# A change to a kernel

A Trainium2 kernel in raw Bass. Each change is traced through the code before it is run; then its result is given, and at the end why.

## The inputs

From the reference program:

~~~python
kernel_name = 'mk_decoder_postln_d2_seqx_r8_f597c8'
~~~

The reference program's inputs, by name, type and shape:

~~~text
x: float32 [32, 128, 128]
ctx_1024: float32 [32, 128, 128]
L0_attn_Wq: float32 [128, 2048]
L0_attn_Wk: float32 [128, 2048]
L0_attn_Wv: float32 [128, 2048]
L0_attn_Wo: float32 [2048, 128]
L0_attn_omega: float32 [16, 32]
L0_attn_mu_raw: float32 [16]
L0_attn_sigma_raw: float32 [16]
L0_attn_eta_raw: float32 [16]
L0_attn_gamma_raw: float32 [16]
L0_attn_tau: float32 [16]
L0_attn_nu_raw: float32 [16]
L0_xattn_igate_w: float32 [8, 384]
L0_xattn_igate_b: float32 [8]
L0_xattn_fgate_w: float32 [8, 384]
L0_xattn_fgate_b: float32 [8]
L0_xattn_ln_scale: float32 [128]
L0_ffn_gate_w: float32 [128, 8]
L0_ffn_gate_b: float32 [8]
L0_ffn_sh_w1: float32 [128, 512]
L0_ffn_sh_b1: float32 [512]
L0_ffn_sh_w2: float32 [512, 128]
L0_ffn_sh_b2: float32 [128]
L0_ffn_ew1: float32 [8, 128, 512]
L0_ffn_eb1: float32 [8, 512]
L0_ffn_ew2: float32 [8, 512, 128]
L0_ffn_eb2: float32 [8, 128]
L1_attn_Wqt: float32 [128, 32]
L1_attn_Wkt: float32 [128, 32]
L1_attn_Wqs: float32 [128, 96]
L1_attn_Wks: float32 [128, 96]
L1_attn_Wv: float32 [128, 128]
L1_attn_Wout: float32 [128, 128]
L1_attn_bout: float32 [128]
L1_attn_w_sigma: float32 [1]
L1_xattn_W: float32 [128, 256]
L1_xattn_b: float32 [128]
L1_ffn_gate_w: float32 [8, 128]
L1_ffn_lb_bias: float32 [8]
L1_ffn_expert_gate_w: float32 [8, 64, 128]
L1_ffn_expert_up_w: float32 [8, 64, 128]
L1_ffn_expert_down_w: float32 [8, 128, 64]
L1_ffn_shared_gate_w: float32 [128, 128]
L1_ffn_shared_up_w: float32 [128, 128]
L1_ffn_shared_down_w: float32 [128, 128]
~~~

## The kernel

This version passes the check below. Parts that the changes do not touch are left out, as marked.

~~~python
import math
from contextlib import ExitStack
import concourse.bass as bass
from concourse import mybir
B, N, D = 32, 128, 128
GB = 4
G = B // GB
W = GB * N
H0, DH0 = 16, 64
H1, DH1 = 8, 16
E0, I0 = 8, 512
CH = I0 // 128
TOPK = 2
BLOCKS = TOPK * GB + E0 - 1
LOAD = (BLOCKS + GB - 1) // GB
UNITS = 2 + BLOCKS
UPS, GELUS, DOWNS = CH + BLOCKS, CH + BLOCKS * CH, UNITS
RING = 5
# ... lines 19 to 21 left out
E1, I1 = 8, 64
PAIRS = E1 * I1 // 128
BLK = PAIRS + 1
NEG = -1.0e30
LNS = 3
def tally(g, ahead, per, k):
    return g * per + (ahead * per + k)
def decoder(nc, a, out, x5_scratch, x5T_scratch, x_sorted, y_sorted):
# ... lines 30 to 33 left out
    X = mybir.AxisListType.X
    with ExitStack() as ctx:
        def sb(name, *shape, dtype=fp32):
            return ctx.enter_context(nc.sbuf_tensor(name, list(shape), dtype))
        def sem(name):
            return ctx.enter_context(nc.semaphore(name))
        bank = [ctx.enter_context(nc.psum_tensor(f"bank{i}", [128, W], fp32)) for i in range(8)]
        def rows(ap, d=D):
            return ap[:, 0:GB * d].rearrange("p (b d) -> p b d", b=GB)
        work = sb("work", 128, 24 * W)
        wk = [work[:, i * W:(i + 1) * W] for i in range(24)]
        streamed = ("x_row", "x_T", "ctx_row", "ctx_T", "w_routed")
        phase2 = ("w_g1", "w_u1", "w_d1", "sel2")
# ... lines 47 to 54 left out
        ident, dist, mask_ij, mask_ji, tramp, cols = (res[k] for k in
                                                      ("ident", "dist", "mask_ij", "mask_ji", "tramp", "cols"))
        sgn, top_rows, low_rows, ones_col = (cols[:, i:i + 1] for i in range(4))
# ... lines 58 to 60 left out
        rank = cols[:, 32:40]
        block_no = cols[0:1, 72:72 + BLOCKS]
        before, ones_sq = res["before"], res["ones_sq"]
# ... lines 64 to 66 left out
        x5T_all, x5_all = (table_space[:, i * G * W:(i + 1) * G * W].rearrange("p (g n) -> p g n", g=G)
                           for i in range(2))
        late, at = {}, 2 * G * W
# ... lines 70 to 84 left out
        act_row = [sb(f"act_row{i}", 128, GB, D) for i in range(2)]
        act_T, seq_T = sb("act_T", 128, W), sb("seq_T", 128, W)
        row_x = sb("row_x", 128, GB, D)
        resid_x, resid_a = rows(wk[13]), rows(wk[22])
        hid = [sb(f"hid{c}", 128, W)[:] for c in range(CH)]
        moe_bias, acc = sb("moe_bias", 128, GB, D), sb("acc", 128, GB, D)
        tok = sb("tok", 128, GB, D)
        w_ring = [sb(f"w_ring{i}", 128, 2 * I0 + CH) for i in range(RING)]
# ... lines 93 to 104 left out
        norm_x, norm_t = Norm("norm_x"), Norm("norm_t")
# ... lines 106 to 120 left out
        slot_id = sb("slot_id", 128, TOPK * GB, dtype=u32)
        nblk, blk_end, blk_base = (sb(n, 128, E0) for n in ("nblk", "blk_end", "blk_base"))
        past, owner_f = sb("past", 1, BLOCKS, E0), sb("owner_f", 1, BLOCKS)
        owner = sb("owner", 1, BLOCKS, dtype=i32)
        v2 = work[:, 18 * W:22 * W].rearrange("p (b h w) -> p b h w", b=GB, h=H2)
        max2 = sb("max2", 128, GB, SLOTS, QUADS)
        m2_parts = [m_parts, sb("m2_parts", 72, W, dtype=bf16)]
        q2, k2, ctx2, rden2 = wk[0], [wk[1], wk[2], wk[3], wk[16]], hid[1], wk[17]
        with_bout, with_xb = hid[2], hid[3]
# ... lines 130 to 138 stand in the diff
        loaded, loaded_first, tables, par_a, par_v = (sem(n) for n in (
            "loaded", "loaded_first", "tables", "par_a", "par_v"))
        in_x, in_ctx = sem("in_x"), sem("in_ctx")
        chain_v, chain_a = sem("chain_v"), sem("chain_a")
        q_proj, k_proj, v_proj = sem("q_proj"), sem("k_proj"), sem("v_proj")
        q_parts, k_parts, qk_rot = sem("q_parts"), sem("k_parts"), sem("qk_rot")
        squares, norms, norms_sb, diag_done = sem("squares"), sem("norms"), sem("norms_sb"), sem("diag_done")
        norm_sums, norm_sums_sb = sem("norm_sums"), sem("norm_sums_sb")
        v_sb, score, maha, log_done = sem("v_sb"), sem("score"), sem("maha"), sem("log_done")
        logits, exped, prob, prob_T, prob_T_sb = (sem(n) for n in
                                                  ("logits", "exped", "prob", "prob_T", "prob_T_sb"))
        fold, fold_sb, sums_inv, head_out = (sem(n) for n in ("fold", "fold_sb", "sums_inv", "head_out"))
        x_tr, x_T_sb, t_tr, t_T_sb = (sem(n) for n in ("x_tr", "x_T_sb", "t_tr", "t_T_sb"))
        attn_out, ctx_read, v2_clear = sem("attn_out"), sem("ctx_read"), sem("v2_clear")
        half_down = sem("half_down")
        gates, gate_v, gate_a, gate_rows, gate_T, gate_aT, gate_eM = (sem(n) for n in (
            "gates", "gate_v", "gate_a", "gate_rows", "gate_T", "gate_aT", "gate_eM"))
        gate_max, gate_tot = sem("gate_max"), sem("gate_tot")
        mx_bc, arg_done, dmat, ctx_masked, qk1, c_done, num = (sem(n) for n in (
            "mx_bc", "arg_done", "dmat", "ctx_masked", "qk1", "c_done", "num"))
        rt_logit, rt_v, rt_a, rt_w, rt_wT, rt_wT_sb, xb_done = (sem(n) for n in (
            "rt_logit", "rt_v", "rt_a", "rt_w", "rt_wT", "rt_wT_sb", "xb_done"))
        up, gelu, down, moe_acc = sem("up"), sem("gelu"), sem("down"), sem("moe_acc")
        rt_picked, ranks, rank_read, slots_in, owners_in = (sem(n) for n in (
            "rt_picked", "ranks", "rank_read", "slots_in", "owners_in"))
        cleared, scattered, gathered, y_out = sem("cleared"), sem("scattered"), sem("gathered"), sem("y_out")
        w_in, x_in, y_stored = ([sem(f"{n}{i}") for i in range(k)] for n, k in
                                (("w_in", RING), ("x_in", 2), ("y_stored", 2)))
        quad_tr, quad_T = sem("quad_tr"), sem("quad_T")
        qkv2, q2_sb, v2_sb, k2_masked, s2, mx2, mx2_T, mx2_sb, sT2, p2, o2 = (sem(n) for n in (
            "qkv2", "q2_sb", "v2_sb", "k2_masked", "s2", "mx2", "mx2_T", "mx2_sb", "sT2", "p2", "o2"))
# ... lines 170 to 178 stand in the diff
        block = ctx.enter_context(nc.Block())
        DRAIN = H0 + 1
        IN_SLOT = ((), (), (0,), (1, 2), (3, 4), (5, 6))
        def quad_blocks(q):
# ... lines 183 to 188 stand in the diff
        def _(sp):
            for name in for_tables:
                sp.dma_start(res[name][:], a[name]).then_inc(loaded_first, 16)
            for name in rest:
                sp.dma_start(res[name][:], a[name]).then_inc(loaded, 16)
            sp.sem_inc(stored, 16)
            sp.sem_inc(out_done, 16)
            def group_of(name, g, ahead=0):
                return a[name][bass.ds(g + ahead, 1)].rearrange("g p n -> (g p) n")
            def load_context(g, ahead=0):
                sp.dma_start(ctx_T[:], group_of("ctx_T", g, ahead)).then_inc(in_ctx, 16)
                sp.dma_start(wk[23][:], group_of("ctx_row", g, ahead)).then_inc(in_ctx, 16)
            def quad_rows(scratch, q):
                return scratch[GB * q * N:(GB * q + quad_blocks(q)) * N].rearrange("(i p) d -> p i d", p=N)
            def store_tail(g, d):
                sp.wait_ge(t_T_sb, tally(g, d, LNS, LNS))
                sp.dma_start(x5_scratch[bass.ds(g + d, 1)].rearrange("g p n -> (g p) n"),
                             act_row[0][:].rearrange("p b d -> p (b d)")).then_inc(stored, 16)
                sp.dma_start(x5T_scratch[bass.ds(g + d, 1)].rearrange("g p n -> (g p) n"),
                             seq_T[:]).then_inc(stored, 16)
            def load_weights(j, freed=None):
                e = sp.value_load(owner[0:1, j:j + 1], min_val=0, max_val=E0 - 1)
                if freed is not None:
                    sp.wait_ge(half_down, freed)
                sp.dma_start(w_ring[j % RING][:], a["w_routed"][bass.ds(e, 1)].rearrange("e p n -> (e p) n")
# ... lines 214 to 226 stand in the diff
                        sp.wait_ge(quad_tr, g * LOAD + j // GB + 1)
                        load_rows(j // GB + 2)
                    if j + RING < BLOCKS:
                        load_weights(j + RING, g * DOWNS + 3 + j)
                    q = j // GB
                    if j == GB * q + quad_blocks(q) - 1:
                        sp.wait_ge(y_out, g * BLOCKS + j + 1)
                        sp.dma_start(quad_rows(y_sorted, q), y_quad[q % 2][:, 0:quad_blocks(q)]
                                     ).then_inc(y_stored[q % 2], 16)
            sp.wait_ge(tables, 1)
            load_context(0)
            for q in range(LOAD):
                sp.dma_start(quad_rows(x_sorted, q), tok[:, 0:quad_blocks(q)]).then_inc(cleared, 16)
            sp.wait_ge(ctx_read, 1)
            load_context(1)
            first_blocks(0)
            blocks(0)
            for g in range(1, G - 1):
                sp.wait_ge(ctx_read, g + 1)
                load_context(g, 1)
                store_tail(g, -1)
# ... lines 248 to 265 stand in the diff
                             act_row[0][:]).then_inc(out_done, 16)
            sp.wait_ge(out_done, 16 * G + 16)
        @block.vector
        def _(dve):
            v = nc.vector
            count = [0]
            def link(ins):
                count[0] += 1
                ins.then_inc(chain_v, 1)
                dve.wait_ge(chain_v, count[0])
            def restart():
                dve.sem_clear(chain_v)
                count[0] = 0
# ... lines 279 to 329 left out
            link(v.scalar_tensor_tensor(turns, red, math.pi / 2, turns, ALU.add, ALU.add))
            v.tensor_scalar(turns, turns, PI, -PI, ALU.min, ALU.max).then_inc(par_v, 1)
            link(v.reciprocal(rnu, nu))
            link(v.tensor_scalar(rnu, rnu, -2.0, None, ALU.mult))
# ... lines 334 to 340 stand in the diff
                last = v.scalar_tensor_tensor(wgt[:, h], dec[:, h], rnu[:, h:h + 1], wgt[:, h], ALU.mult, ALU.mult)
            link(last)
            mask_b = mask_ij[:].unsqueeze(1).broadcast_to([128, H0, N])
# ... lines 344 to 350 left out
            def norm_stats(n, src):
                for b in range(GB):
                    last = v.bn_stats(n.st[:, b, :], src[:, b])
                link(last)
                for b in range(GB):
                    last = v.bn_aggr(n.mv[:, b, :], n.st[:, b, :])
                last.then_inc(n.stats, 1)
            def norm_apply(n, g, i, src, dst, per=LNS, ahead=0):
                dve.wait_ge(n.ready, tally(g, ahead, per, i + 1))
                for b in range(GB):
                    last = v.tensor_scalar(dst[:, b], src[:, b], n.mv[:, b, 0:1], n.rstd[:, b:b + 1],
                                           ALU.subtract, ALU.mult)
                last.then_inc(n.out, 1)
            def norm(n, g, i, src, dst, per=LNS, ahead=0):
                norm_stats(n, src)
                norm_apply(n, g, i, src, dst, per, ahead)
            def inverse_root(n):
                half, y, y2 = half_var[:], n.rstd[:], root[:]
# ... lines 369 to 377 left out
            def bc(m):
                return m.unsqueeze(2).broadcast_to([128, m.shape[1], 8])
            def top2(p, oh1, oh2, m1, m2, t, r):
                rk = rank.unsqueeze(1).broadcast_to([128, m1.shape[1], 8])
# ... lines 382 to 391 left out
            half = ((slice(0, DH0), slice(DH0, 128)), (slice(DH0, 128), slice(0, DH0)))
# ... lines 393 to 528 left out
            pr, oh1, oh2, t, ex = (r[:] for r in rt)
            m1, m2, r, ssum, rs = (q[:] for q in r1)
# ... lines 531 to 574 left out
            def add_shared(g):
                dve.wait_ge(half_down, g * DOWNS + 2)
                dve.wait_ge(xb_done, g * 2 + 2)
                v.tensor_tensor(acc[:], rows(bank[6]), moe_bias[:], ALU.add).then_inc(moe_acc, 1)
            def take_rows(q, g):
                dve.wait_ge(quad_tr, g * LOAD + q + 1)
                if q >= 2:
                    dve.wait_ge(up, g * UPS + CH + GB * (q - 1))
                n = quad_blocks(q) * N
                v.tensor_copy(xT_quad[q % 2][:, 0:n], bank[5][:, 0:n]).then_inc(quad_T, 1)
            def take_block(i, g):
                dve.wait_ge(half_down, g * DOWNS + 3 + i)
                q = i // GB
                if q >= 2 and i % GB == 0:
                    dve.wait_ge(y_stored[q % 2], g * (LOAD // 2 * 16) + q // 2 * 16)
                v.tensor_copy(y_quad[q % 2][:, i % GB], rows(bank[y_bank(i)])[:, i % GB]).then_inc(y_out, 1)
# ... lines 591 to 598 left out
            def heads_and_experts(g, d, heads, experts, tail):
# ... lines 600 to 650 left out
                if experts:
                    take_block(9, g)
                    take_rows(3, g)
                    take_block(10, g)
                if heads:
                    gates_columns(g, d)
                if experts:
                    for i in range(11, BLOCKS):
                        take_block(i, g)
# ... lines 660 to 666 stand in the diff
                    rest_of = rden2[0:8, :]
                    dve.wait_ge(mx2_T, g * 2 + i + 1)
                    link(v.tensor_copy(P[0:8, :], bank[7][0:8, :]))
# ... lines 670 to 672 left out
                for n in range(SLOTS):
                    dve.wait_ge(s2, g * SLOTS + n + 1)
                    for r in range(QUADS):
                        v.tensor_reduce(max2[:, :, n, r], rows(ring2[(4 * n + r) % 6]), X, ALU.max).then_inc(mx2, 1)
# ... lines 677 to 692 left out
            def centre_of(n, g, i, d):
                dve.wait_ge(n.ready, tally(g, d, LNS, i + 1))
                v.scalar_tensor_tensor(centre[:], n.mv[:, :, 0], -1.0, n.rstd[:], ALU.mult, ALU.mult).then_inc(centred, 1)
            def tail_out(g, d):
                dve.wait_ge(y2, tally(g, d, 1, 1))
                norm_stats(norm_t, rows(bank[2]))
            def tail_mix(g, d):
                dve.wait_ge(y3, tally(g, d, 1, 1))
                norm_stats(norm_t, rows(bank[6]))
            def tail_logits(g, d):
                dve.wait_ge(rl_logit, tally(g, d, 1, 1))
                v.tensor_tensor(logit1[:, bass.ds(g + d, 1)].rearrange("p g b e -> p (g b) e"),
                                bank[7][:, 0:GB * E1].rearrange("p (b e) -> p b e", b=GB),
                                res["lb_bias"][:].unsqueeze(1).broadcast_to([128, GB, E1]),
                                ALU.add).then_inc(rl_v, 1)
# ... lines 708 to 714 left out
            restart()
            heads_and_experts(0, 1, True, True, False)
            xattn(0, 1)
            attn1(0, True)
            for g in range(1, G - 1):
                restart()
# ... lines 721 to 728 stand in the diff
            tail_out(G - 1, 0)
            centre_of(norm_t, G - 1, 1, 0)
            tail_mix(G - 1, 0)
# ... lines 732 to 801 stand in the diff
            def link(ins):
                count[0] += 1
                ins.then_inc(chain_a, 1)
                act.wait_ge(chain_a, count[0])
            def restart():
                act.sem_clear(chain_a)
                count[0] = 0
            def fn(o, i, f, **k):
                return nc.scalar.activation(o, i, f, **k)
# ... lines 811 to 815 left out
            fn(p_sig[:], par[:, 80:97], ACT.Exp, scale=-1.0).then_inc(par_a, 1)
            act.wait_ge(par_v, 2)
            link(fn(dec_inv[:], dec[:], ACT.Exp, scale=-1.0))
            fn(dec[:], dec[:], ACT.Exp).then_inc(par_a, 1)
            act.wait_ge(par_v, 3)
            link(fn(bias_t[:], bias_t[:], ACT.Ln))
            fn(wgt[:], bias_t[:], ACT.Exp, scale=-1.0).then_inc(par_a, 1)
# ... lines 823 to 826 left out
            act.preload_act_table_set("natural_log_exp_and_others")
            for c in range(4):
                act.wait_ge(fold, c + 1)
                fn(vo[:, 4 * c:4 * c + 4].rearrange("p h d -> p (h d)"), bank[c][:], ACT.Copy).then_inc(fold_sb, 1)
            def norm(n, g, i, per=LNS, ahead=0):
# ... lines 832 to 839 stand in the diff
                              scale=norm_t.rstd[:, b:b + 1])
                last.then_inc(norm_t.out, 1)
            def t_to_T(g, i, src_bank, d=0):
                act.wait_ge(t_tr, tally(g, d, LNS, i + 1))
                fn(seq_T[:], src_bank[:], ACT.Copy).then_inc(t_T_sb, 1)
# ... lines 845 to 916 left out
            def gelus(j, g, last=False):
# ... lines 918 to 930 left out
            def heads_and_experts(g, d, heads, experts, tail):
# ... lines 932 to 966 left out
            def attn1(g, more):
# ... lines 968 to 978 left out
                for n in range(SLOTS):
# ... lines 980 to 982 left out
                    for r in range(QUADS):
                        k = 4 * n + r
                        fn(prob2[k % 8], ring2[(16 + k) % 6][:], ACT.Exp).then_inc(p2, 1)
                act.wait_ge(sums2, g + 1)
                link(fn(rden2, bank[7][:], ACT.Ln))
                fn(rden2, rden2, ACT.Exp, scale=-1.0).then_inc(sums2_inv, 1)
# ... lines 989 to 995 left out
            restart()
            heads_and_experts(0, 1, True, True, False)
            xattn(0, 1)
            attn1(0, True)
            for g in range(1, G - 1):
                restart()
# ... lines 1002 to 1010 stand in the diff
            norm_tail(G - 1, 1, bank[2], act_row[1])
# ... lines 1012 to 1039 stand in the diff
            def load_x(g, ahead=0):
                for name, tile in (("x_T", x_T[:]), ("x_row", x_row[:].rearrange("p b d -> p (b d)"))):
                    q.dma_start(tile, a[name][bass.ds(g + ahead, 1)].rearrange("g p n -> (g p) n")).then_inc(in_x, 16)
            def attn0_slot(s, g, d):
# ... lines 1044 to 1066 left out
            def scatter(g, i):
                q.indirect_dma_start(x_sorted, bass.IndirectOffsetOnAxis(ap=slot_id[:, i:i + 1], axis=0),
                                     tok[:, i % GB], None).then_inc(scattered, 16)
# ... lines 1070 to 1105 left out
            def heads(g, d, with_tail, experts=True):
                for s in range(H0 + 5):
                    if experts and s == 3:
                        pool.wait_ge(slots_in, g + 1)
# ... lines 1110 to 1127 left out
            attn1(0)
            for g in range(1, G - 1):
                heads(g, 1, True)
                pool.wait_ge(attn_out, g + 2)
# ... lines 1132 to 1140 stand in the diff
                gather(G - 1, i)
# ... lines 1142 to 1151 stand in the diff
                return nc.tensor.matmul(o, l, r, start=start, stop=stop, skip_group_check=True)
            def transposes(dst, src, sem_out):
                for b in range(GB):
                    last = nc.tensor.transpose(rows(dst)[:, b], src[:, b], ident[:])
# ... lines 1156 to 1220 left out
            def experts_up(j, g, d, heads):
# ... lines 1222 to 1241 left out
            def experts_down(j, g, d, heads):
# ... lines 1243 to 1268 left out
            def rows_T(q, g, d, heads):
                if q == 0 and heads:
                    pe.wait_ge(logits, tally(g, d, H0, H0))
                if q > 0:
                    pe.wait_ge(quad_T, g * LOAD + q)
                pe.wait_ge(x_in[q % 2], g * (LOAD // 2 * 16) + q // 2 * 16 + 16)
                for b in range(quad_blocks(q)):
                    last = nc.tensor.transpose(rows(bank[5])[:, b], x_quad[q % 2][:, b], ident[:])
                last.then_inc(quad_tr, 1)
# ... lines 1278 to 1289 left out
            def heads_and_experts(g, d, heads, experts, tail):
# ... lines 1291 to 1491 left out
            def tail_out(g, d):
                pe.wait_ge(in_bias, tally(g, d, 2, 1))
                mm(bank[2][:], ident[:], with_bout, stop=False)
                pe.wait_ge(o2_T, tally(g, d, 1, 1))
                for b in range(GB):
                    last = mm(rows(bank[2])[:, b], rows(ctx2)[:, b], res["wout2"][:], start=False)
                last.then_inc(y2, 1)
                pe.wait_ge(ctx_mean, tally(g, d, 1, 1))
                for b in range(GB):
                    mm(rows(bank[6])[:, b], cbc[:, b], res["w2x"][:], start=b == 0, stop=False)
            def tail_mix(g, d):
                pe.wait_ge(norm_t.out, tally(g, d, LNS, 2))
                transposes(bank[7], act_row[1], t_tr)
                pe.wait_ge(t_T_sb, tally(g, d, LNS, 2))
                for b in range(GB):
                    mm(rows(bank[6])[:, b], rows(seq_T)[:, b], res["w1x"][:], start=False, stop=False)
                pe.wait_ge(in_bias, tally(g, d, 2, 2))
                mm(bank[6][:], ident[:], with_xb, start=False).then_inc(y3, 1)
            def tail_T(g, d):
                pe.wait_ge(norm_t.out, tally(g, d, LNS, 3))
                transposes(bank[2], act_row[0], t_tr)
            def tail_logits(g, d):
                pe.wait_ge(t_T_sb, tally(g, d, LNS, 3))
                for b in range(GB):
                    last = mm(bank[7][:, b * E1:b * E1 + E1], rows(seq_T)[:, b], res["gw1"][:], start=b == 0)
                last.then_inc(rl_logit, 1)
# ... lines 1518 to 1525 left out
            heads_and_experts(0, 1, True, True, False)
# ... lines 1527 to 1529 left out
            for g in range(1, G - 1):
                pe.wait_ge(in_x, g * 32 + 64)
                heads_and_experts(g, 1, True, True, True)
# ... lines 1533 to 1592 stand in the diff
    c = np.ascontiguousarray
    def row_groups(x):
        return c(x.reshape(G, GB, N, D).transpose(0, 2, 1, 3).reshape(G, N, W))
    def T_groups(x):
        return c(x.reshape(G, GB, N, D).transpose(0, 3, 1, 2).reshape(G, D, W))
# ... lines 1598 to 1619 left out
    a = dict(
        x_row=pad(row_groups(f["x"])), x_T=pad(T_groups(f["x"])),
        ctx_row=row_groups(f["ctx_1024"]), ctx_T=T_groups(f["ctx_1024"]),
        ident=np.eye(128, dtype=f32),
# ... lines 1624 to 1646 left out
        before=(i[:, None] < i).astype(f32), ones_sq=np.ones((128, 128), f32),
# ... lines 1648 to 1654 left out
        w_g1=c(np.concatenate([f["L1_ffn_expert_gate_w"].reshape(E1 * I1, D), f["L1_ffn_shared_gate_w"]])
               .reshape(BLK, 128, D).transpose(2, 0, 1)),
        w_u1=c(np.concatenate([f["L1_ffn_expert_up_w"].reshape(E1 * I1, D), f["L1_ffn_shared_up_w"]])
               .reshape(BLK, 128, D).transpose(2, 0, 1)),
        w_d1=c(np.concatenate([f["L1_ffn_expert_down_w"].transpose(0, 2, 1).reshape(E1 * I1, D),
                               f["L1_ffn_shared_down_w"].T]).reshape(BLK, 128, D).transpose(1, 0, 2)),
        sel2=c(np.broadcast_to((e[:, None, None] == (2 * np.arange(PAIRS)[:, None] + (i // 64))), (8, PAIRS, 128))
# ... lines 1662 to 1664 left out
def kernel(**inputs):
# ... lines 1666 to 1672 left out
    x5 = nc.dram_tensor("x5_scratch", (G, 128, W), fp32, kind="Internal").ap()
    x5T = nc.dram_tensor("x5T_scratch", (G, 128, W), fp32, kind="Internal").ap()
# ... lines 1675 to 1678 left out
~~~

## The check

Each version is built for the chip and then run in the instruction-level simulator with its race detector on. The run must end, and the outputs must be finite and agree with the reference within bounds. A version can fail by a data race, a semaphore race, a deadlock, NaN or inf, wrong values, a read of memory that it has not written, or a refusal by the build. The simulator fills memory that was never written with NaN and refuses most reads of bytes that still belong to an earlier tile.

## Change 1, to the kernel above

~~~diff
--- before.py
+++ after.py
@@ -130,9 +130,8 @@
         prob2 = [wk[i] for i in (4, 5, 6, 7, 8, 9, 14, 15)]
         ring2 = [bank[i] for i in (3, 4, 5, 0, 1, 2)]
         csum, cbc = sb("csum", 128, GB), rows(wk[11])
-        sel = sb("sel", 128, GB, E1)
-        logit1, sel1 = sb("logit1", 128, G, GB, E1), sb("sel1", 128, G + 1, GB, E1)
-        router_sum = sb("router_sum", 128, 2, E1)
+        logit1, sel1 = sb("logit1", 128, G, GB, E1), sb("sel1", 128, G, GB, E1)
+        router_sum = sb("router_sum", 128, 2, 2, E1)
         wmean = sb("wmean", 8, 4)
         selT, sel2b = sb("selT", 8, W, dtype=bf16), sb("sel2b", 8, PAIRS, 128, dtype=bf16)
         wmean_row = sb("wmean_row", 128, PAIRS)
@@ -170,9 +169,9 @@
         o2_T, y2, y3, ctx_mean = (sem(n) for n in ("o2_T", "y2", "y3", "ctx_mean"))
         sums2, sums2_inv = sem("sums2"), sem("sums2_inv")
         rl_logit, rl_v, rl_a, stored = (sem(n) for n in ("rl_logit", "rl_v", "rl_a", "stored"))
-        sel_here, mean_rows, sum_read = sem("sel_here"), sem("mean_rows"), sem("sum_read")
+        sel_cast, mean_rows, sum_read, scaled = sem("sel_cast"), sem("mean_rows"), sem("sum_read"), sem("scaled")
         in_bias, gate_proj = sem("in_bias"), sem("gate_proj")
-        in2_all = 16 * (len(phase2) + 4)
+        in2_all = 16 * (len(phase2) + 2)
         tot, sums_done, in2, selT_ps, selT_sb = (sem(n) for n in ("tot", "sums_done", "in2", "selT_ps", "selT_sb"))
         gup, silu, h_done, y4, out_done = (sem(n) for n in ("gup", "silu", "h_done", "y4", "out_done"))
         norm_f = Norm("norm_f", norm_t)
@@ -183,6 +182,13 @@
             return min(GB, BLOCKS - GB * q)
         def y_bank(i):
             return 7 if i > 3 and i % 2 == 0 else 6
+        KEPT = 2
+        AHEAD = 2
+        def hidden_tile(g, p):
+            k = g * BLK + p
+            return w_ring[k // 2][:, k % 2 * W:k % 2 * W + W] if g < KEPT else wk[2 + p][:]
+        def silu_tile(g, p):
+            return wk[(10, 12)[p % 2]] if g < KEPT else wk[p % 2]
         def prob_T_bank(h):
             return 6 if h < H0 - 5 else (h - (H0 - 5)) % 2
         @block.sync
@@ -214,13 +220,22 @@
                              ).then_inc(w_in[j % RING], 16)
             def load_rows(q):
                 sp.dma_start(x_quad[q % 2][:, 0:quad_blocks(q)], quad_rows(x_sorted, q)).then_inc(x_in[q % 2], 16)
+            def keep_tail(g):
+                sp.wait_ge(t_T_sb, g * LNS + LNS)
+                sp.dma_start(x5T_all[:, g], seq_T[:]).then_inc(stored, 16)
+                sp.dma_start(x5_all[:, g], act_row[0][:].rearrange("p b d -> p (b d)")).then_inc(stored, 16)
             def first_blocks(g):
+                if g == G - 1:
+                    sp.wait_ge(owners_in, g + 1)
+                    for j in range(RING):
+                        load_weights(j)
                 sp.wait_ge(scattered, g * (TOPK * GB * 16) + TOPK * GB * 16)
                 sp.wait_ge(owners_in, g + 1)
                 load_rows(0)
                 load_rows(1)
-                for j in range(RING):
-                    load_weights(j)
+                if g < G - 1:
+                    for j in range(RING):
+                        load_weights(j)
             def blocks(g):
                 for j in range(BLOCKS):
                     if j % GB == 0 and j // GB + 2 < LOAD:
@@ -248,18 +263,16 @@
                 first_blocks(g)
                 blocks(g)
             g = G - 1
-            store_tail(g, -1)
-            first_blocks(g)
             sp.wait_ge(attn_out, G)
             for name in phase2:
                 sp.dma_start(late[name], a[name]).then_inc(in2, 16)
-            sp.wait_ge(stored, 32 * g + 16)
-            sp.dma_start(x5T_all[:, 0:g], x5T_scratch[0:g].rearrange("g p n -> p g n")).then_inc(in2, 16)
-            sp.dma_start(x5_all[:, 0:g], x5_scratch[0:g].rearrange("g p n -> p g n")).then_inc(in2, 16)
+            sp.wait_ge(stored, 32 * (g - 1) + 16)
+            sp.dma_start(x5T_all[:, 0:g - 1], x5T_scratch[0:g - 1].rearrange("g p n -> p g n")).then_inc(in2, 16)
+            sp.dma_start(x5_all[:, 0:g - 1], x5_scratch[0:g - 1].rearrange("g p n -> p g n")).then_inc(in2, 16)
+            first_blocks(g)
+            keep_tail(g - 1)
             blocks(g)
-            sp.wait_ge(t_T_sb, g * LNS + LNS)
-            sp.dma_start(x5T_all[:, g], seq_T[:]).then_inc(in2, 16)
-            sp.dma_start(x5_all[:, g], act_row[0][:].rearrange("p b d -> p (b d)")).then_inc(in2, 16)
+            keep_tail(g)
             for g in range(0, G):
                 sp.wait_ge(norm_f.out, g + 2)
                 sp.dma_start(out[bass.ds(g, 1)].rearrange("g b t d -> t (g b) d"),
@@ -334,7 +347,6 @@
             v.memset(v1[:], 1.0)
             v.memset(m_parts[:], 0.0)
             v.memset(m2_parts[1][:], 0.0)
-            v.memset(sel1[:, G], 0.0)
             v.memset(tok[:], 0.0)
             dve.wait_ge(par_a, 4)
             for h in range(H0):
@@ -660,7 +672,10 @@
             def experts_norm(g):
                 combine(g)
                 dve.wait_ge(stored, g * 32 + 16)
-                norm(norm_t, g, 0, acc, act_row[0])
+                norm_stats(norm_t, acc)
+                dve.wait_ge(norm_t.stats, g * LNS + 1)
+                inverse_root(norm_t)
+                norm_apply(norm_t, g, 0, acc, act_row[0])
             def attn1(g, more):
                 def split_max(i):
                     P = m2_parts[i]
@@ -721,8 +736,76 @@
                 heads_and_experts(g, 1, True, True, True)
                 xattn(g, 1)
                 attn1(g, True)
+            def choose(step, lo, k):
+                n = k * GB
+                ex, pr, oh1, oh2, t = (work[:, i * B * E1:i * B * E1 + n * E1].rearrange("p (b e) -> p b e", b=n)
+                                       for i in range(5))
+                m1, m2, r, ssum, rs = (wk[6][:, i * B:i * B + n] for i in range(5))
+                rk = rank.unsqueeze(1).broadcast_to([128, n, E1])
+                def best(p, oh, m):
+                    link(v.tensor_reduce(m, p, X, ALU.max))
+                    link(v.tensor_tensor(oh, p, bc(m), ALU.is_equal))
+                    link(v.tensor_tensor(oh, oh, rk, ALU.mult))
+                    link(v.tensor_reduce(r, oh, X, ALU.max))
+                    link(v.tensor_tensor(oh, rk, bc(r), ALU.is_equal))
+                if step == 0:
+                    dve.wait_ge(rl_a, 2 if lo else 1)
+                    link(v.tensor_scalar(ex, ex, 1.0, None, ALU.add))
+                    link(v.reciprocal(pr, ex))
+                if step == 1:
+                    best(pr, oh1, m1)
+                    link(v.scalar_tensor_tensor(t, oh1, -4.0, pr, ALU.mult, ALU.add))
+                if step == 2:
+                    best(t, oh2, m2)
+                if step == 3:
+                    link(v.tensor_tensor(ssum, m1, m2, ALU.add))
+                    link(v.tensor_scalar(ssum, ssum, 1.0e-8, None, ALU.add))
+                    link(v.reciprocal(rs, ssum))
+                    link(v.tensor_tensor(sel1[:, lo:lo + k].rearrange("p g b e -> p (g b) e"), oh1, oh2, ALU.add))
+                    link(v.tensor_tensor(oh1, oh1, bc(m1), ALU.mult))
+                if step == 4:
+                    link(v.tensor_tensor(oh2, oh2, bc(m2), ALU.mult))
+                    link(v.tensor_tensor(oh1, oh1, oh2, ALU.add))
+                    link(v.tensor_tensor(oh1, oh1, bc(rs), ALU.mult))
+                    part = router_sum[:, 1 if lo else 0]
+                    v.tensor_reduce(part[:, 0], sel1[:, lo:lo + k].rearrange("p g b e -> p e (g b)"), X, ALU.add)
+                    v.tensor_reduce(part[:, 1], oh1.rearrange("p b e -> p e b"), X, ALU.add).then_inc(sums_done, 1)
+            def hidden1(p, g):
+                n = g * BLK + p + 1
+                dve.wait_ge(silu, n)
+                dve.wait_ge(gup, n)
+                h, act_of = hidden_tile(g, p), silu_tile(g, p)
+                if p < PAIRS:
+                    link(v.tensor_tensor(h, bank[2 + p % 2][:], act_of[:], ALU.mult))
+                    v.tensor_tensor(h, bank[4 + p % 2][:], h, ALU.mult).then_inc(h_done, 1)
+                else:
+                    v.tensor_tensor(h, bank[2 + p % 2][:], act_of[:], ALU.mult).then_inc(h_done, 1)
+            def last_experts(g):
+                for i in (1, 2):
+                    if i == 1:
+                        tail_out(g, -1)
+                    else:
+                        tail_mix(g, -1)
+                    dve.wait_ge(norm_t.stats, tally(g, -1, LNS, i + 1))
+                    inverse_root(norm_t)
+                    centre_of(norm_t, g, i, -1)
+                tail_logits(g, -1)
+                take_rows(0, g)
+                add_shared(g)
+                for i in range(BLOCKS):
+                    take_block(i, g)
+                    if i in (1, 5, 9):
+                        take_rows(i // GB + 1, g)
+                    if i in (3, 5, 7, 9, 11):
+                        choose((i - 3) // 2, 0, G - 1)
+                dve.wait_ge(in2, in2_all)
+                v.tensor_copy(sel2b[:], late["sel2"]).then_inc(sel_cast, 1)
+                for p in range(BLK):
+                    hidden1(p, 0)
+                for p in range(AHEAD):
+                    hidden1(p, 1)
             restart()
-            heads_and_experts(G - 1, 1, False, True, True)
+            last_experts(G - 1)
             experts_norm(G - 1)
             scale_q2(G - 1)
             attn1(G - 1, False)
@@ -732,70 +815,54 @@
             centre_of(norm_t, G - 1, 2, 0)
             tail_logits(G - 1, 0)
             restart()
-            dve.wait_ge(rl_a, 1)
-            half_tiles = [work[:, i * B * E1:(i + 1) * B * E1].rearrange("p (b e) -> p b e", b=B) for i in range(5)]
-            ex, pr, oh1, oh2, t = half_tiles
-            m1, m2, r, ssum, rs = (wk[5][:, i * B:(i + 1) * B] for i in range(5))
-            link(v.tensor_scalar(ex, ex, 1.0, None, ALU.add))
-            link(v.reciprocal(pr, ex))
-            top2(pr, oh1, oh2, m1, m2, t, r)
-            link(v.tensor_tensor(ssum, m1, m2, ALU.add))
-            link(v.tensor_scalar(ssum, ssum, 1.0e-8, None, ALU.add))
-            link(v.reciprocal(rs, ssum))
-            link(v.tensor_tensor(sel1[:, 0:G].rearrange("p g b e -> p (g b) e"), oh1, oh2, ALU.add))
-            link(v.tensor_tensor(oh1, oh1, bc(m1), ALU.mult))
-            link(v.tensor_tensor(oh2, oh2, bc(m2), ALU.mult))
-            link(v.tensor_tensor(oh1, oh1, oh2, ALU.add))
-            link(v.tensor_tensor(oh1, oh1, bc(rs), ALU.mult))
-            v.tensor_reduce(router_sum[:, 0], sel1[:, 0:G].rearrange("p g b e -> p e (g b)"), X, ALU.add)
-            v.tensor_reduce(router_sum[:, 1], oh1.rearrange("p b e -> p e b"), X, ALU.add).then_inc(sums_done, 1)
-            restart()
+            for step in range(5):
+                choose(step, G - 1, 1)
+            for p in range(AHEAD, PAIRS):
+                hidden1(p, 1)
             dve.wait_ge(tot, 1)
-            link(v.tensor_copy(wmean[:, 0:2], bank[0][0:8, 0:2]))
+            link(v.tensor_copy(wmean[:, 0:2], bank[7][0:8, 0:2]))
             link(v.tensor_scalar(wmean[:, 0:1], wmean[:, 0:1], 1.0, None, ALU.max))
             link(v.reciprocal(wmean[:, 2:3], wmean[:, 0:1]))
             v.tensor_tensor(wmean[:, 3:4], wmean[:, 1:2], wmean[:, 2:3], ALU.mult).then_inc(norm_f.out, 1)
-            dve.wait_ge(in2, in2_all)
-            v.tensor_copy(sel2b[:], late["sel2"])
+            hidden1(PAIRS, 1)
             dve.wait_ge(mean_rows, 1)
-            link(v.tensor_copy(wmean_row[:], bank[0][:, 0:PAIRS]))
+            link(v.tensor_copy(wmean_row[:], bank[7][:, 0:PAIRS]))
             for p in range(PAIRS):
                 last = v.tensor_scalar(late["w_d1"][:, p], late["w_d1"][:, p], wmean_row[:, p:p + 1], None, ALU.mult)
-            last.then_inc(h_done, 1)
-            dve.sem_inc(sum_read, 1)
-            def hidden1(p, g, d):
-                n = lambda k: tally(g, d, BLK, k)
-                dve.wait_ge(silu, n(p + 1))
-                dve.wait_ge(gup, n(p + 1))
-                hid = wk[2 + p]
-                if p < PAIRS:
-                    link(v.tensor_tensor(hid[:], bank[2 + p % 2][:], wk[p % 2][:], ALU.mult))
-                    v.tensor_tensor(hid[:], bank[4 + p % 2][:], hid[:], ALU.mult).then_inc(h_done, 1)
-                else:
-                    v.tensor_tensor(hid[:], bank[2 + p % 2][:], wk[p % 2][:], ALU.mult).then_inc(h_done, 1)
-            def sum1(g, d):
-                dve.wait_ge(y4, tally(g, d, 1, 1))
-                x5 = x5_all[:, bass.ds(g + d, 1)].rearrange("p g (b d) -> p (g b) d", b=GB)
+            last.then_inc(scaled, 1)
+            def sum1(g):
+                dve.wait_ge(y4, g + 1)
+                if g == 1:
+                    dve.wait_ge(norm_f.out, 2)
+                x5 = x5_all[:, g].rearrange("p (b d) -> p b d", b=GB)
                 link(v.tensor_tensor(acc[:], rows(bank[7]), x5, ALU.add))
                 dve.sem_inc(sum_read, 1)
                 norm_stats(norm_f, acc)
-            def norm1(g, d):
-                dve.wait_ge(out_done, tally(g, d, 16, 16))
-                norm_apply(norm_f, g, 0, acc, act_row[0], per=1, ahead=d)
-            def ffn1(g, d, before):
+            def norm1(g):
+                if g == 0:
+                    dve.wait_ge(stored, 32 * G + 16)
+                dve.wait_ge(out_done, g * 16 + 16)
+                norm_apply(norm_f, g, 0, acc, act_row[0], per=1)
+            hidden1(0, 2)
+            sum1(0)
+            hidden1(1, 2)
+            norm1(0)
+            sum1(1)
+            hidden1(2, 2)
+            norm1(1)
+            hidden1(3, 2)
+            hidden1(4, 2)
+            for g in range(3, G):
                 restart()
-                for p in range(BLK):
-                    hidden1(p, g, d)
-                    if before and p == 0:
-                        sum1(g, d - 1)
-                    if before and p == 3:
-                        norm1(g, d - 1)
-            ffn1(0, 0, False)
-            for g in range(0, G - 1):
-                ffn1(g, 1, True)
+                hidden1(0, g)
+                sum1(g - 1)
+                for p in (1, 2, 3):
+                    hidden1(p, g)
+                norm1(g - 1)
+                hidden1(4, g)
             restart()
-            sum1(G - 1, 0)
-            norm1(G - 1, 0)
+            sum1(G - 1)
+            norm1(G - 1)
         @block.scalar
         def _(act):
             count = [0]
@@ -832,8 +899,9 @@
                 act.wait_ge(n.stats, tally(g, ahead, per, i + 1))
                 link(fn(n.ln[:], n.mv[:, :, 1], ACT.Ln, bias=res["cols"][:, 5:6]))
                 fn(n.rstd[:], n.ln[:], ACT.Exp, scale=-0.5).then_inc(n.ready, 1)
-            def norm_tail(g, i, src_bank, dst, d=0):
-                norm(norm_t, g, i, ahead=d)
+            def norm_tail(g, i, src_bank, dst, d=0, rooted=False):
+                if not rooted:
+                    norm(norm_t, g, i, ahead=d)
                 act.wait_ge(centred, tally(g, d, 2, i))
                 for b in range(GB):
                     last = fn(dst[:, b], rows(src_bank)[:, b], ACT.Identity, bias=centre[:, b:b + 1],
@@ -1002,9 +1070,41 @@
                 heads_and_experts(g, 1, True, True, True)
                 xattn(g, 1)
                 attn1(g, True)
+            def router_exps(lo, k):
+                act.wait_ge(rl_v, lo + k)
+                fn(work[:, 0:k * GB * E1], logit1[:, lo:lo + k].rearrange("p g b e -> p (g b e)"), ACT.Exp,
+                   scale=-1.0).then_inc(rl_a, 1)
+            def choices1(g):
+                act.wait_ge(selT_ps, g + 1)
+                fn(selT[:], bank[6][0:8, :], ACT.Copy).then_inc(selT_sb, 1)
+            def silu1(p, g):
+                act.wait_ge(gate_proj, g * BLK + p + 1)
+                if p >= 2:
+                    act.wait_ge(h_done, g * BLK + p - 1)
+                fn(silu_tile(g, p)[:], bank[p % 2][:], ACT.Silu).then_inc(silu, 1)
+            def norm1(g):
+                act.preload_act_table_set("natural_log_exp_and_others")
+                norm(norm_f, g, 0, per=1)
+            def last_experts(g):
+                norm_tail(g, 1, bank[2], act_row[1], -1, True)
+                gelus(0, g)
+                t_to_T(g, 1, bank[7], -1)
+                norm_tail(g, 2, bank[6], act_row[0], -1, True)
+                gelus(1, g)
+                t_to_T(g, 2, bank[2], -1)
+                router_exps(0, G - 1)
+                for j in range(2, UNITS):
+                    gelus(j, g)
+                choices1(0)
+                for p in range(PAIRS):
+                    silu1(p, 0)
+                choices1(1)
+                silu1(PAIRS, 0)
+                for p in range(AHEAD):
+                    silu1(p, 1)
+                act.preload_act_table_set("natural_log_exp_and_others")
             restart()
-            heads_and_experts(G - 1, 1, False, True, True)
-            norm(norm_t, G - 1, 0)
+            last_experts(G - 1)
             t_to_T(G - 1, 0, bank[6])
             mask_k2(G - 1)
             attn1(G - 1, False)
@@ -1012,28 +1112,30 @@
             t_to_T(G - 1, 1, bank[7])
             norm_tail(G - 1, 2, bank[6], act_row[0])
             t_to_T(G - 1, 2, bank[2])
-            act.wait_ge(rl_v, G)
-            fn(work[:, 0:B * E1], logit1[:].rearrange("p g b e -> p (g b e)"), ACT.Exp, scale=-1.0).then_inc(rl_a, 1)
-            act.wait_ge(selT_ps, 1)
-            fn(selT[:], bank[6][0:8, :], ACT.Copy).then_inc(selT_sb, 1)
-            def ffn1(g, d, before):
+            router_exps(G - 1, 1)
+            restart()
+            for p in range(AHEAD, PAIRS):
+                silu1(p, 1)
+            choices1(2)
+            silu1(PAIRS, 1)
+            silu1(0, 2)
+            silu1(1, 2)
+            norm1(0)
+            silu1(2, 2)
+            norm1(1)
+            silu1(3, 2)
+            choices1(3)
+            silu1(4, 2)
+            for g in range(3, G):
                 restart()
-                for p in range(BLK):
-                    if p == PAIRS:
-                        act.wait_ge(selT_ps, tally(g, d, 1, 2))
-                        fn(selT[:], bank[6][0:8, :], ACT.Copy).then_inc(selT_sb, 1)
-                    act.wait_ge(gate_proj, tally(g, d, BLK, p + 1))
-                    if p >= 2:
-                        act.wait_ge(h_done, tally(g, d, BLK, p))
-                    fn(wk[p % 2][:], bank[p % 2][:], ACT.Silu).then_inc(silu, 1)
-                    if before and p == 2:
-                        act.preload_act_table_set("natural_log_exp_and_others")
-                        norm(norm_f, g, 0, per=1, ahead=d - 1)
-            ffn1(0, 0, False)
-            for g in range(0, G - 1):
-                ffn1(g, 1, True)
-            act.preload_act_table_set("natural_log_exp_and_others")
-            norm(norm_f, G - 1, 0, per=1)
+                for p in range(3):
+                    silu1(p, g)
+                norm1(g - 1)
+                silu1(3, g)
+                if g + 1 < G:
+                    choices1(g + 1)
+                silu1(4, g)
+            norm1(G - 1)
         @block.gpsimd
         def _(pool):
             q = nc.gpsimd
@@ -1132,9 +1234,11 @@
                 load_x(g, 2)
                 xattn(g, 1)
                 attn1(g)
+            pool.wait_ge(slots_in, G)
+            for i in range(GB):
+                scatter(G - 1, i)
             tail(G - 1, -1)
-            pool.wait_ge(slots_in, G)
-            for i in range(TOPK * GB):
+            for i in range(GB, TOPK * GB):
                 scatter(G - 1, i)
             rows_back(G - 1)
             for i in range(TOPK * GB):
@@ -1142,10 +1246,6 @@
             q.memset(work[:, 18 * W:22 * W], 0.0).then_inc(v2_clear, 1)
             attn1(G - 1)
             tail(G - 1, 0)
-            pool.wait_ge(sums_done, 1)
-            for g in range(0, G + 1):
-                q.tensor_copy(sel[:], sel1[:, bass.ds(g, 1)].rearrange("p g b e -> p (g b) e")).then_inc(sel_here, 1)
-                pool.wait_ge(selT_ps, g + 1)
         @block.tensor
         def _(pe):
             def mm(o, l, r, start=True, stop=True):
@@ -1533,60 +1633,109 @@
                 xattn(g, 1)
                 project2(g, True)
                 attn1(g, g + 2, True)
-            heads_and_experts(G - 1, 1, False, True, True)
+            def choices_of(k):
+                pe.wait_ge(sums_done, 1 if k < G - 1 else 2)
+                if k == 0:
+                    pe.wait_ge(y_out, G * BLOCKS)
+                else:
+                    pe.wait_ge(selT_sb, k)
+                for b in range(GB):
+                    last = nc.tensor.transpose(bank[6][0:8, b * N:b * N + N], sel1[:, k, b], ident[:])
+                last.then_inc(selT_ps, 1)
+            def block_up(p, g):
+                if p == 0 and g >= G - 2:
+                    pe.wait_ge(stored, 32 * g + 48)
+                if p != 1 and g + p:
+                    pe.wait_ge(h_done, g * BLK + max(p - 1, 0))
+                mm(bank[p % 2][:], late["w_g1"][:, p], x5T_all[:, g]).then_inc(gate_proj, 1)
+                last = mm(bank[2 + p % 2][:], late["w_u1"][:, p], x5T_all[:, g])
+                if p < PAIRS:
+                    pe.wait_ge(sel_cast, 1)
+                    pe.wait_ge(selT_sb, g + 1)
+                    last = mm(bank[4 + p % 2][:], sel2b[:, p], selT[:])
+                last.then_inc(gup, 1)
+            def block_down(p, g):
+                pe.wait_ge(h_done, g * BLK + p + 1)
+                if p == 0 and g == 0:
+                    pe.wait_ge(scaled, 1)
+                elif p == 0:
+                    pe.wait_ge(sum_read, g)
+                for b in range(GB):
+                    last = mm(rows(bank[7])[:, b], rows(hidden_tile(g, p))[:, b], late["w_d1"][:, p],
+                              start=p == 0 and b == 0, stop=p == BLK - 1)
+                if p == BLK - 1:
+                    last.then_inc(y4, 1)
+            def last_experts(g):
+                tail_out(g, -1)
+                pe.wait_ge(rt_wT_sb, g + 1)
+                pe.wait_ge(rank_read, g + 1)
+                experts_up(0, g, 0, False)
+                tail_mix(g, -1)
+                experts_up(1, g, 0, False)
+                tail_T(g, -1)
+                experts_down(0, g, 0, False)
+                tail_logits(g, -1)
+                experts_down(1, g, 0, False)
+                rows_T(0, g, 0, False)
+                experts_up(2, g, 0, False)
+                for j in range(3, UNITS + 1):
+                    if j < UNITS:
+                        experts_up(j, g, 0, False)
+                    experts_down(j - 1, g, 0, False)
+                    if j in (4, 8, 12):
+                        rows_T(j // 4, g, 0, False)
+                pe.wait_ge(in2, in2_all)
+                choices_of(0)
+                for p in range(BLK):
+                    if p == PAIRS:
+                        choices_of(1)
+                    block_up(p, 0)
+                for p in range(AHEAD):
+                    block_up(p, 1)
+            last_experts(G - 1)
+            pe.wait_ge(h_done, BLK + AHEAD)
             project2(G - 1, False)
             attn1(G - 1, G, False)
             tail_out(G - 1, 0)
             tail_mix(G - 1, 0)
             tail_T(G - 1, 0)
             tail_logits(G - 1, 0)
-            pe.wait_ge(sums_done, 1)
-            mm(bank[0][0:8, 0:1], router_sum[:, 0], ones_col)
-            mm(bank[0][0:8, 1:2], router_sum[:, 1], ones_col, start=False).then_inc(tot, 1)
-            pe.wait_ge(in2, in2_all)
+            for p in range(AHEAD, PAIRS):
+                block_up(p, 1)
+            choices_of(2)
+            pe.wait_ge(sums_done, 2)
+            for i in range(2):
+                for half in range(2):
+                    last = mm(bank[7][0:8, i:i + 1], router_sum[:, half, i], ones_col, start=i + half == 0)
+            last.then_inc(tot, 1)
+            block_up(PAIRS, 1)
             pe.wait_ge(norm_f.out, 1)
             for p in range(PAIRS):
-                last = mm(bank[0][:, p:p + 1], late["sel2"][:, p], wmean[:, 3:4], start=p == 0)
+                last = mm(bank[7][:, p:p + 1], late["sel2"][:, p], wmean[:, 3:4], start=p == 0)
             last.then_inc(mean_rows, 1)
-            def transpose_choices(k):
-                pe.wait_ge(sel_here, k)
-                for b in range(GB):
-                    last = nc.tensor.transpose(bank[6][0:8, b * N:b * N + N], sel[:, b], ident[:])
-                last.then_inc(selT_ps, 1)
-            def block_up(p, g, d):
-                n = lambda k: tally(g, d, BLK, k)
-                x5T = x5T_all[:, bass.ds(g + d, 1)].rearrange("p g n -> p (g n)")
-                if p != 1:
-                    pe.wait_ge(h_done, n(max(p, 1)))
-                mm(bank[p % 2][:], late["w_g1"][:, p], x5T).then_inc(gate_proj, 1)
-                last = mm(bank[2 + p % 2][:], late["w_u1"][:, p], x5T)
-                if p < PAIRS:
-                    pe.wait_ge(selT_sb, tally(g, d, 1, 1))
-                    last = mm(bank[4 + p % 2][:], sel2b[:, p], selT[:])
-                last.then_inc(gup, 1)
-            def block_down(p, g, d):
-                pe.wait_ge(h_done, tally(g, d, BLK, p + 2))
-                if p == 0:
-                    pe.wait_ge(sum_read, tally(g, d, 1, 1))
-                for b in range(GB):
-                    last = mm(rows(bank[7])[:, b], rows(wk[2 + p])[:, b], late["w_d1"][:, p],
-                              start=p == 0 and b == 0, stop=p == BLK - 1)
-                if p == BLK - 1:
-                    last.then_inc(y4, 1)
-            def ffn1(g, d, before):
-                block_up(0, g, d)
-                if before:
-                    block_down(BLK - 1, g, d - 1)
+            block_up(0, 2)
+            for p in range(BLK):
+                block_down(p, 0)
+            block_up(1, 2)
+            for p in range(BLK):
+                block_down(p, 1)
+            block_up(2, 2)
+            block_down(0, 2)
+            block_down(1, 2)
+            block_up(3, 2)
+            block_down(2, 2)
+            choices_of(3)
+            block_up(4, 2)
+            block_down(3, 2)
+            for g in range(3, G):
+                block_up(0, g)
+                block_down(BLK - 1, g - 1)
                 for p in range(1, BLK):
-                    if p == PAIRS:
-                        transpose_choices(tally(g, d, 1, 2))
-                    block_up(p, g, d)
-                    block_down(p - 1, g, d)
-            transpose_choices(1)
-            ffn1(0, 0, False)
-            for g in range(0, G - 1):
-                ffn1(g, 1, True)
-            block_down(BLK - 1, G - 1, 0)
+                    if p == PAIRS and g + 1 < G:
+                        choices_of(g + 1)
+                    block_up(p, g)
+                    block_down(p - 1, g)
+            block_down(BLK - 1, G - 1)
 def layouts(inp):
     import numpy as np
     f = {k: np.asarray(v) for k, v in inp.items()}
~~~

### Trace

1. The diff, hunk by hunk.
- Tiles: `sel` removed, `sel1` loses slice G, `router_sum` becomes [128, 2, 2, E1].
- Semaphores: `sel_here` out, `sel_cast` and `scaled` in; `in2_all` becomes 16·(4+2) = 96.
- `hidden_tile`, `silu_tile`: groups 0 and 1 use `w_ring` and `wk[10]`, `wk[12]`.
- SP: `keep_tail` counts on `stored`; last-group weights load before the `scattered` wait; phase-2 loads move forward.
- - DVE: memset of `sel1[:, G]` removed; `experts_norm` uses `inverse_root`; new `choose`, `hidden1`, `last_experts`, `sum1`, `norm1`.
- ACT: `rooted` flag; `router_exps`, `choices1`, `silu1`, `last_experts`; `norm(norm_t, G - 1, 0)` removed.
- Pool: scatters split around `tail`; `sel` copy loop removed.
- PE: `choices_of`, `block_up`, `block_down`, `last_experts`; router totals move from bank 0 to bank 7.

2. Constants: G = 8, BLOCKS = 15, LOAD = 4, UNITS = 17, PAIRS = 4, BLK = 5, W = 512.

3. `experts_norm`: is `norm_t.ready` incremented twice for i = 0? DVE's `inverse_root(norm_t)` now runs in `experts_norm`, and the diff removes ACT's `norm(norm_t, G - 1, 0)` for g = 7. The body of `inverse_root` and ACT's `xattn`/`attn1` are left out, so this cannot be decided. For g = 7 the pairing holds: ACT skips with `True` for i = 1, 2 of group 6, where DVE roots.

4. `stored` and `in2`. `stored` starts at 16; `store_tail` for g = 1..6 adds 6·32, giving 208, and SP waits 32·6+16 = 208 before reading scratch 0:6. `keep_tail(6)` gives 240, `keep_tail(7)` 272. PE waits 240 at `block_up(0, 6)` and 272 at g = 7; DVE waits 240 in `experts_norm(7)` and 272 in `norm1(0)`. Can keep_tail(7) increments fill the count of 240? It waits `t_T_sb` ≥ 24, which follows `experts_norm(7)` and its wait at 240. `in2` gets 4+2 DMAs = 96, matching `in2_all`.

5. Early loads into `table_space`. The old code already gated these on `attn_out` ≥ G, and that wait still precedes them. `keep_tail(6)` writes slice 6, disjoint from 0:6. It reads `seq_T` after `t_T_sb` ≥ 21; the next write is ACT's `t_to_T(7, 0)`, behind `t_tr`, `norm_t.out` and DVE's `stored` ≥ 240 wait.

6. SP order: can `keep_tail(6)` ahead of `blocks(7)` deadlock? It needs ACT's `t_to_T(7, 2, bank[2], -1)`, which follows `gelus(0)`, `gelus(1)`, and PE's `tail_T`, which follows `experts_up(0)`, `experts_up(1)`. These are the shared units, before `rows_T(0)`. `first_blocks(7)` needs `scattered` = 8·128; the second four scatters follow Pool's `tail(7, -1)`, whose body is left out. No printed line of that tail waits on SP's later work.

7. `hidden_tile` in `w_ring`. k = 0..9 gives ring 0..4, columns 0:512 or 512:1024 of 1028. The last PE reader is `experts_down(16)`. `hidden1(0, 0)` waits `gup` ≥ 1, incremented by a later matmul, and the Trainium skill, "PSUM — Partial Sum Buffer", states that matmuls complete in program order. Writes are ordered after the reads.

8. `choose` scratch. Five slices at offsets i·256, width 224 for k = 7, span `work[:, 0:1248]`, that is `wk[0]` to `wk[2]`; `wk[6]` holds the scalars. `router_exps(0, 7)` writes 0:224 after `rl_v` ≥ 7, which `tail_logits(7, -1)` supplies. With no heads phase for g = 7, these tiles last served `attn1(6)`, which precedes the tail chain. They next serve `attn1(7)` as `q2`, `k2`, `prob2`, after the projections gated by `h_done` ≥ 7, later than every `choose` step on DVE. The bodies of Pool's `tail` and `rows_back` are left out. For k = 1, `wk[2]` is first written as a hidden tile by `hidden1(0, 2)`, later on the same engine and behind linked steps.

9. `sel1` and `router_sum`. `sums_done` rides the second reduce of step 4; the first reduce and the linked `sel1` write precede it. `choices_of(k)` waits 1 for k < 7 and 2 for k = 7. `router_sum[:, 0]` and `[:, 1]` are both written before the wait at 2. The four total matmuls have `start` only on the first: (0,0) clears bank bits and writes column 0, (0,1) adds, (1,0) overwrites column 1 with its bit clear, (1,1) adds. The sums are right.

10. `h_done` counts. The old extra increment moved to `scaled`, so block (g, p) gives 5g+p+1. `block_up(p, g)` reuses the banks of p−2 and waits 5g+p−1; p = 0 waits 5g, covering block 4 of g−1 in banks 0, 2; p = 1 reuses block 3 of g−1, covered by the earlier wait. `silu1` for p ≥ 2 waits 5g+p−1. For p = 0, 1 the tile is covered through `gate_proj`, after PE's wait.

11. Banks across the attention gap. `block_up(0, 0)` writes banks 0, 2, 4 after `choices_of(0)` waits `y_out` ≥ 120; `block_up(1, 0)` writes bank 5, whose `take_rows(3)` copy precedes `take_block(14)`. `choices_of(1)` leaves bank 6 read by `choices1(1)`, covered by `selT_sb` ≥ 2 in `block_up(0, 1)`. After the gap `block_up(2, 1)` writes bank 2, last read by `t_to_T(7, 2)`; PE's `tail_logits` waited `t_T_sb` ≥ 24. `selT` keeps group 1's choices, since `choices1(2)` waits `selT_ps` ≥ 3, issued after `block_up(3, 1)`.

12. Bank 7. The totals write follows DVE's `tail_logits` read: `sums_done` ≥ 2 comes after it. `mean_rows` matmuls wait `norm_f.out` ≥ 1, after the linked copy. `block_down(0, 0)` waits `scaled`, after the linked `wmean_row` copy. `block_down(0, g)` waits `sum_read` ≥ g, incremented after the `link` in `sum1(g−1)`.

13. `silu_tile` `wk[10]`, `wk[12]` for p = 2, 3, 4 of group 1. `silu1(2, 1)` follows `gate_proj` ≥ 8, after PE's whole tail. Their other users are left out.

14. Phase-2 ordering, hand run. PE `block_up(0, 2)` needs `h_done` ≥ 10 from `hidden1(4, 1)`, before DVE's `mean_rows` wait, and PE issued `mean_rows` earlier. `sum1(0)` needs `y4` ≥ 1; `hidden1(1, 2)` needs `block_up(1, 2)`, which has no wait on `sum_read`. ACT `norm1(0)` follows `silu1(1, 2)`; `silu1(2, 2)` needs `block_up(2, 2)`, after `block_down(·, 1)` and `sum_read` ≥ 1. DVE `sum1(1)` precedes `hidden1(2, 2)`; ACT `norm1(1)` follows `silu1(2, 2)`. No cycle appears. `sum1(1)` waits `norm_f.out` ≥ 2, so `acc` and the statistics are free; `sum1(2)` follows `norm1(1)` with linked and waited ops between.

15. `restart()` clears. In the g ≥ 3 loops each clear follows completed links. ACT's new `restart()` after `router_exps(7, 1)` has no pending `chain_a` increment, as that op counts on `rl_a`.

16. Weighing. No printed line gives a certain fault. The open risks are a double `norm_t.ready` increment (step 3), scratch sharing in `wk[0..2]`, `wk[6]`, `wk[10]`, `wk[12]` against unseen users, and unseen bank guards for PE's new `last_experts` order. The riskiest new printed access is the hidden write into `w_ring`, closed by `dve.wait_ge(gup, n)`. A pass is the likeliest single outcome, with a data race next.

Verdict before the run: it passes the check (chance of passing: 57 in 100).

### Result

The version passed the check. It also gave the right result on a Trainium2 chip.

## Why change 1 passed

A near version failed with a data race:

~~~text
RaceCondition: Single-core race (core 0)
WRITE(acc) without proper synchronization with prior op READ(acc) which is DVE instruction #3984, but this WRITE is only synchronized with DVE instructions through #3982.
Prior Instruction I-9063 : DVE TensorScalarPtr wait:S[norm_f_ready]>=1 out=[dt.float32@act_row0_set:[[512, 128], [1, 128]]] in=[dt.float32@acc_set:[[512, 128], [1, 128]], dt.float32@norm_t_mv_set:[[8, 128], [1, 1]], dt.float32@norm_t_rstd_set:[[4, 128], [1, 1]]] op0=AluOpType.subtract reverse0=False op1=AluOpType.mult reverse1=False apply_transpose=False is_tensor_scalar_addr=False is_scalar_tensor_tensor=False is_tensor_tensor_scan=False negate_second_output=False 
[cut]
~~~

From that version to this one:

~~~diff
--- before.py
+++ after.py
@@ -833,4 +833,6 @@
             def sum1(g):
                 dve.wait_ge(y4, g + 1)
+                if g == 1:
+                    dve.wait_ge(norm_f.out, 2)
                 x5 = x5_all[:, g].rearrange("p (b d) -> p b d", b=GB)
                 link(v.tensor_tensor(acc[:], rows(bank[7]), x5, ALU.add))
~~~

The tightest place is the reuse of `acc` in the new hand-ordered DVE sequence `norm1(0)`, `sum1(1)`. `norm1(0)` runs `norm_apply`, whose four `tensor_scalar` ops read `acc`. The next DVE instruction is `link(v.tensor_tensor(acc[:], rows(bank[7]), x5, ALU.add))` in `sum1(1)`, which overwrites `acc`.

The rule comes from the message: a DVE write must be synchronized with an earlier DVE read of the same bytes, and queue order does not count. In the near version the write was covered only through #3982, while I-9063, the op with `wait:S[norm_f_ready]>=1` that reads `acc_set`, is #3984. The message is cut before the writer. The add in `sum1(1)` is the first write of `acc` after `norm1(0)`, and the wait placed ahead of it is the only difference between the two versions.

The added `dve.wait_ge(norm_f.out, 2)` closes this. The `wmean` op gives 1 and the last op of `norm_apply` for group 0 gives 2, so the write waits for those reads to complete.

For g = 2 to 6 a `hidden1` with p < PAIRS lies between `norm1(g - 1)` and `sum1(g)`: `hidden1(3, 2)` and `hidden1(0, 3)` for g = 2, then `hidden1(0, g + 1)`. Its `link` waits on a later DVE op. For g = 7 only `hidden1(4, 7)` lies between, and it has no `link`. There `sum1(7)` waits `y4` ≥ 8 from `block_down(4, 7)`, which waits `h_done` ≥ 40, the increment of `hidden1(4, 7)`. The old `ffn1` had the same protection from `hidden1(0, ...)` ahead of `sum1`.

The skill page "VectorE: DVE Perf Modes" measures same-engine read-after-write only. The near version on a chip: not run.

The trace in hindsight. Step 14 held the deciding check: `sum1(1)` waits `norm_f.out` ≥ 2, which frees `acc`. Step 16 named the `w_ring` write as the riskiest access, while the near version's race lies at `acc`.



Step 3 left the `norm_t.ready` count open because lines were left out. Steps 6, 8, 11 and 13 rested partly on unseen bodies: Pool's `tail`, `gelus`, `attn1`, the expert bank use, and other users of `wk[10]` and `wk[12]`. Step 6 assumed that `experts_up(0)` and `experts_up(1)` are the shared units.

The run settles the doubled `ready` increment, the scratch sharing and the bank guards: it ended with no race or deadlock and correct values, and the chip run was also right.

To carry over. When a raw Bass change reorders a VectorE stream so that a write to a tile directly follows ops that read it, check for a completion wait between them: a wait on the readers' semaphore, a linked later op, or a wait on another engine that itself waited for a later VectorE op. List the pairs per loop trip, since a hand-peeled trip can lose the `link` that covers the others.
